# First full version of a fused graph-attention plus three-layer GRU kernel in raw Bass, with batch b+1's attention interleaved into batch b's GRU layers on all five queues

A Trainium2 kernel in raw Bass, reviewed for correctness before it was run.

## The reference

~~~python
import numpy as np
import jax
import jax.numpy as jnp
def _softmax(x, axis=-1):
    return jax.nn.softmax(x, axis=axis)
def _gelu(x):
    return jax.nn.gelu(x, approximate=True)
def _silu(x):
    return jax.nn.silu(x)
def _sigmoid(x):
    return jax.nn.sigmoid(x)
def _layernorm(x, axis=-1, eps=1e-05):
    m = jnp.mean(x, axis=axis, keepdims=True)
    v = jnp.var(x, axis=axis, keepdims=True)
    return (x - m) / jnp.sqrt(v + eps)
def _scatter_add(tgt, idx, src, axis=0):
    return tgt.at[idx].add(src)
def _segment_sum(src, seg, n):
    return jax.ops.segment_sum(src, seg, n)
kernel_name = 'mk_adj_preln_d2_adj_r2_1f0bf1'
def setup_inputs(seed: int=0):
    np.random.seed(seed)
    _w = jnp.asarray
    def _rec_inputs():
        import jax
        import jax.numpy as jnp
        _gk = jax.random.key(seed)
        x = -0.0002928 + 1 * jax.random.normal(jax.random.fold_in(_gk, 1), (8, 1024, 128), jnp.float32)
        _a = jax.random.bernoulli(jax.random.fold_in(_gk, 2), 0.00195312, (8, 1024, 1024))
        adj = _a.astype(jnp.int32)
        return (x, adj)
    x, adj = _rec_inputs()
    def _L0_gnn_setup():
        import jax, jax.numpy as jnp
        import numpy as np
        B, N, F_IN, F_OUT = (16, 512, 128, 128)
        ALPHA = 0.2
        NEG_BIG = -9000000000000000.0
        key = jax.random.key(seed)
        k1, k2, k3, k4 = jax.random.split(key, 4)
        h = jax.random.normal(k1, (B, N, F_IN), dtype=jnp.float32)
        adj = jax.random.randint(k2, (B, N, N), 0, 2, dtype=jnp.int32)
        def xavier(k, shape, gain=1.414):
            fan_in, fan_out = (shape[0], shape[1])
            bound = gain * np.sqrt(6.0 / (fan_in + fan_out))
            return jax.random.uniform(k, shape, dtype=jnp.float32, minval=-bound, maxval=bound)
        W = xavier(k3, (F_IN, F_OUT))
        a = xavier(k4, (2 * F_OUT, 1))
        return {'h': h, 'adj': adj, 'W': W, 'a': a}
    _L0_gnn_all = _L0_gnn_setup()
    _L0_gnn_in = {k: v for k, v in _L0_gnn_all.items() if k in ('W', 'a')}
    del _L0_gnn_all
    def _L1_gnn_setup():
        import jax, jax.numpy as jnp
        import numpy as np
        OUT = 128
        NUM_LAYERS = 3
        def _gru_cell(inp, h, w_ih, w_hh, b_ih, b_hh):
            gi = inp @ w_ih.T + b_ih
            gh = h @ w_hh.T + b_hh
            i_r, i_z, i_n = jnp.split(gi, 3, axis=-1)
            h_r, h_z, h_n = jnp.split(gh, 3, axis=-1)
            r = jax.nn.sigmoid(i_r + h_r)
            z = jax.nn.sigmoid(i_z + h_z)
            n = jnp.tanh(i_n + r * h_n)
            return (1.0 - z) * n + z * h
        key = jax.random.key(seed)
        ks = jax.random.split(key, 8)
        B, N, D = (32, 256, 128)
        x = jax.random.normal(ks[0], (B, N, D), dtype=jnp.float32)
        adj = jax.random.randint(ks[1], (B, N, N), 0, 2, dtype=jnp.int32)
        s = 1.0 / np.sqrt(OUT)
        weight = jax.random.uniform(ks[2], (NUM_LAYERS, OUT, OUT), jnp.float32, -s, s)
        w_ih = jax.random.uniform(ks[3], (3 * OUT, OUT), jnp.float32, -s, s)
        w_hh = jax.random.uniform(ks[4], (3 * OUT, OUT), jnp.float32, -s, s)
        b_ih = jax.random.uniform(ks[5], (3 * OUT,), jnp.float32, -s, s)
        b_hh = jax.random.uniform(ks[6], (3 * OUT,), jnp.float32, -s, s)
        return {'x': x, 'adj': adj, 'weight': weight, 'w_ih': w_ih, 'w_hh': w_hh, 'b_ih': b_ih, 'b_hh': b_hh}
    _L1_gnn_all = _L1_gnn_setup()
    _L1_gnn_in = {k: v for k, v in _L1_gnn_all.items() if k in ('weight', 'w_ih', 'w_hh', 'b_ih', 'b_hh')}
    del _L1_gnn_all
    return {'x': x, 'adj': adj, 'L0_gnn_W': _L0_gnn_in['W'], 'L0_gnn_a': _L0_gnn_in['a'], 'L1_gnn_weight': _L1_gnn_in['weight'], 'L1_gnn_w_ih': _L1_gnn_in['w_ih'], 'L1_gnn_w_hh': _L1_gnn_in['w_hh'], 'L1_gnn_b_ih': _L1_gnn_in['b_ih'], 'L1_gnn_b_hh': _L1_gnn_in['b_hh']}
def reference(x, adj, L0_gnn_W, L0_gnn_a, L1_gnn_weight, L1_gnn_w_ih, L1_gnn_w_hh, L1_gnn_b_ih, L1_gnn_b_hh):
    import jax
    import jax.numpy as jnp
    def _L0_gnn_ref(h, adj, W, a):
        import jax, jax.numpy as jnp
        import numpy as np
        B, N, F_IN, F_OUT = (16, 512, 128, 128)
        ALPHA = 0.2
        NEG_BIG = -9000000000000000.0
        Wh = jnp.matmul(h, W)
        a1 = a[:F_OUT, 0]
        a2 = a[F_OUT:, 0]
        e_i = jnp.einsum('bnf,f->bn', Wh, a1)
        e_j = jnp.einsum('bnf,f->bn', Wh, a2)
        e = e_i[:, :, None] + e_j[:, None, :]
        e = jnp.where(e > 0, e, ALPHA * e)
        e = jnp.where(adj > 0, e, NEG_BIG)
        attention = jax.nn.softmax(e, axis=2)
        h_prime = jnp.matmul(attention, Wh)
        return jax.nn.elu(h_prime)
    def _L1_gnn_ref(x, adj, weight, w_ih, w_hh, b_ih, b_hh):
        import jax, jax.numpy as jnp
        import numpy as np
        OUT = 128
        NUM_LAYERS = 3
        def _gru_cell(inp, h, w_ih, w_hh, b_ih, b_hh):
            gi = inp @ w_ih.T + b_ih
            gh = h @ w_hh.T + b_hh
            i_r, i_z, i_n = jnp.split(gi, 3, axis=-1)
            h_r, h_z, h_n = jnp.split(gh, 3, axis=-1)
            r = jax.nn.sigmoid(i_r + h_r)
            z = jax.nn.sigmoid(i_z + h_z)
            n = jnp.tanh(i_n + r * h_n)
            return (1.0 - z) * n + z * h
        A = (adj != 0).astype(x.dtype)
        h = x
        L = weight.shape[0]
        for i in range(L):
            m = jnp.einsum('bnd,de->bne', h, weight[i])
            aggr = jnp.einsum('bst,bsd->btd', A, m)
            h = _gru_cell(aggr, h, w_ih, w_hh, b_ih, b_hh)
        return h
    h = jnp.maximum(_layernorm(x, axis=-1), 0.0)
    x = x + _L0_gnn_ref(h, adj, L0_gnn_W, L0_gnn_a)
    h = jnp.maximum(_layernorm(x, axis=-1), 0.0)
    x = x + _L1_gnn_ref(h, adj, L1_gnn_weight, L1_gnn_w_ih, L1_gnn_w_hh, L1_gnn_b_ih, L1_gnn_b_hh)
    return x
_drawn_inputs = setup_inputs
def setup_inputs(seed=0):
    import zlib
    import numpy as np
    out = dict(_drawn_inputs(seed))
    spreads = {}
    factors = {'L1_gnn_b_hh': 3.17}
    for name, (base, spread) in spreads.items():
        noise = np.random.default_rng([zlib.crc32(name.encode()), seed]).standard_normal(out[name].shape)
        drawn = base * np.exp(spread * noise) if base else spread * noise
        out[name] = jnp.asarray(drawn.astype(out[name].dtype))
    for name, factor in factors.items():
        out[name] = (out[name] * factor).astype(out[name].dtype)
    return out
~~~

## The kernel

A first version; none has passed the check yet.

The kernel computes both pre-norm residual blocks in one pass: a GAT layer with masked softmax, then a three-step gated graph network. Layer weights are folded into the GRU input weights at setup. While the GRU layers of batch b run, the attention tiles of batch b+1 are slotted between them as "positions", so TensorE, ScalarE, VectorE and GpSimd all stay occupied. Adjacency products use a hi/lo float32r split to keep precision, and two PSUM banks rotate through a fixed job list.

~~~python
from contextlib import ExitStack
import concourse.bass as bass
from concourse import mybir
F32 = mybir.dt.float32
F32R = mybir.dt.float32r
I32 = mybir.dt.int32
ALU = mybir.AluOpType
ACT = mybir.ActivationFunctionType
P = 128
SLOPE = 0.2
NEG_BIG = -9000000000000000.0
LN_EPS = 1e-5
FLT_BIG = 3.0e38
def gat_gru_kernel(nc, x, adj, gat_w, gat_a, layer_w, w_ih, w_hh, b_ih, b_hh, out):
    B, N, F = x.shape
    L = layer_w.shape[0]
    T = N // P
    HALF = N // 2
    TH = T // 2
    assert F == P and HALF == 512 and L == 3 and B % 2 == 0 and B >= 4
    QS = 2 * L
    QH = 2 * (L - 1)
    U = 3
    TA = 4
    x_v = x.rearrange("b (t p) f -> b p t f", p=P)
    adj_v = adj.rearrange("b (t p) n -> b t p n", p=P)
    out_v = out.rearrange("b (c t p) f -> b c p t f", p=P, c=2)
    with ExitStack() as ctx:
        def sb(name, shape, dt=F32):
            return ctx.enter_context(nc.sbuf_tensor(name, [P, *shape], dt))
        def bank(name):
            return ctx.enter_context(nc.psum_tensor(name, [P, HALF], F32))
        def sem(name):
            return ctx.enter_context(nc.semaphore(name))
        ident = sb("ident", [P])
        minus_half = sb("minus_half", [T])
        w0_in = sb("w0_in", [F])
        rows_in = ctx.enter_context(nc.sbuf_tensor("rows_in", [8, F], F32))
        vec = sb("vec", [8])
        a_in, bih_in, bhh_in = vec[:, 0:2], vec[:, 2:5], vec[:, 5:8]
        a_rep = sb("a_rep", [2 + P])
        whhT = sb("whhT", [3 * F])
        cT = sb("cT", [L, 3 * F])
        wa = sb("wa", [2 + P])
        b_sum = sb("b_sum", [3])
        b_rz = sb("b_rz", [3])
        b_hn = sb("b_hn", [3])
        x_nat = [sb(f"x_nat{i}", [T, F]) for i in range(2)]
        adj_in = [sb(f"adj_in{t}", [N], I32) for t in range(TA)]
        edges = [sb(f"edges{i}", [T, N], F32R) for i in range(2)]
        stats = sb("stats", [T, 6])
        mv = sb("mv", [T, 2])
        rstd = sb("rstd", [T])
        wh = sb("wh", [T, F])
        ej = sb("ej", [N])
        ei = sb("ei", [T, 2])
        neg = [sb(f"neg{i}", [N]) for i in range(2)]
        score = [sb(f"score{i}", [N]) for i in range(U)]
        nmax = sb("nmax", [T])
        rowsum = sb("rowsum", [T])
        rinv = sb("rinv", [T])
        score_setup = score[0]
        probT = sb("probT", [T, HALF])
        xn = probT[:, 0:2, :].rearrange("p a (t f) -> p (a t) f", f=F)
        hT = probT[:, 2:4, :].rearrange("p a n -> p (a n)")
        wl_in, wih_in, whh_in = probT[:, 4, 0:L * F], probT[:, 5, 0:3 * F], probT[:, 6, 0:3 * F]
        wT, wihT = score_setup[:, 0:(1 + L) * F], score_setup[:, (1 + L) * F:(4 + L) * F]
        aggT = sb("aggT", [HALF])
        att = sb("att", [TH, F])
        att_e = sb("att_e", [TH, F])
        x1 = [sb(f"x1_{i}", [T, F]) for i in range(2)]
        stats2 = sb("stats2", [TH, 6])
        mv2 = sb("mv2", [TH, 2])
        rstd2 = sb("rstd2", [TH])
        xn2 = sb("xn2", [TH, F])
        h0_hi = sb("h0_hi", [T, F], F32R)
        h0_lo = sb("h0_lo", [T, F], F32R)
        h0T = sb("h0T", [N])
        h_hi = sb("h_hi", [T, F], F32R)
        h_lo = sb("h_lo", [T, F], F32R)
        hkT = sb("hkT", [N])
        gT = [sb(f"gT{c}", [HALF]) for c in range(2)]
        hnb = [sb(f"hnb{c}", [HALF]) for c in range(2)]
        tr = [sb(f"tr{c}", [HALF]) for c in range(2)]
        tz = [sb(f"tz{c}", [HALF]) for c in range(2)]
        nn = [sb(f"nn{c}", [HALF]) for c in range(2)]
        pre = tr
        dd = [sb(f"dd{c}", [HALF]) for c in range(2)]
        out_sb = [nn[c][:].rearrange("p (t f) -> p t f", f=F) for c in range(2)]
        ps_g = [bank("ps_g0"), bank("ps_g1")]
        ps_hn, ps_r, ps_z, ps_in = bank("ps_hn"), bank("ps_r"), bank("ps_z"), bank("ps_in")
        ps_x = [bank("ps_x0"), bank("ps_x1")]
        ps_t = [ps_hn, ps_r]
        w_loaded, x_loaded = sem("w_loaded"), sem("x_loaded")
        adj_loaded = [sem(f"adj_loaded{t}") for t in range(TA)]
        stored = [sem(f"stored{c}") for c in range(2)]
        const_done, setup_pe, setup_dve = sem("const_done"), sem("setup_pe"), sem("setup_dve")
        stats_done, mv_done, vare_done = sem("stats_done"), sem("mv_done"), sem("vare_done")
        rstd_done, xn_done = sem("rstd_done"), sem("xn_done")
        xnT_ps, hT_done = sem("xnT_ps"), sem("hT_done")
        wh_ps, wh_done, ej_ps, ej_done = sem("wh_ps"), sem("wh_done"), sem("ej_ps"), sem("ej_done")
        ei_ps, ei_done = sem("ei_ps"), sem("ei_done")
        mask01_done, neg_done, edges_done = sem("mask01_done"), sem("neg_done"), sem("edges_done")
        sum_done, leaky_done, max_done = sem("sum_done"), sem("leaky_done"), sem("max_done")
        exp_done, probT_ps = sem("exp_done"), sem("probT_ps")
        probT_act, probT_dve = sem("probT_act"), sem("probT_dve")
        agg_ps, aggT_done, att_ps, rinv_done = sem("agg_ps"), sem("aggT_done"), sem("att_ps"), sem("rinv_done")
        att_done, attmin_done, atte_done = sem("att_done"), sem("attmin_done"), sem("atte_done")
        elu_done, x1_done = sem("elu_done"), sem("x1_done")
        stats2_done, mv2_done, vare2_done = sem("stats2_done"), sem("mv2_done"), sem("vare2_done")
        rstd2_done, xn2_done = sem("rstd2_done"), sem("xn2_done")
        h0_hi_done, h0_lo_done = sem("h0_hi_done"), sem("h0_lo_done")
        h0T_ps, h0T_done = sem("h0T_ps"), sem("h0T_done")
        g_ps, g_done = sem("g_ps"), sem("g_done")
        hn_ps, r_ps, z_ps, in_ps = sem("hn_ps"), sem("r_ps"), sem("z_ps"), sem("in_ps")
        hnb_done, tr_done, tz_done, n_done = sem("hnb_done"), sem("tr_done"), sem("tz_done"), sem("n_done")
        rh_done, pre_done, d_done = sem("rh_done"), sem("pre_done"), sem("d_done")
        zd_done, hk_done = sem("zd_done"), sem("hk_done")
        hk_ps, hi_done, lo_done, out_done = sem("hk_ps"), sem("hi_done"), sem("lo_done"), sem("out_done")
        JOBS = ([("xnT", c, hT_done, 2, c + 1) for c in range(2)]
                + [("wh", c, wh_done, 2, c + 1) for c in range(2)]
                + [("ej", c, ej_done, 2, c + 1) for c in range(2)]
                + [("ei", 0, ei_done, 1, 1)])
        def prob_jobs(t):
            return [("probT", 2 * t, probT_act, T, t + 1), ("probT", 2 * t + 1, probT_dve, T, t + 1)]
        for t in range(T):
            JOBS += prob_jobs(t)
            if t == TH - 1:
                JOBS += [("agg", 0, aggT_done, 2, 1)]
            if t == TH:
                JOBS += [("att", 0, att_done, 2, 1)]
            if t == T - 2:
                JOBS += [("h0T", 0, h0T_done, 2, 1)]
        JOBS += [("agg", 1, aggT_done, 2, 2), ("att", 1, att_done, 2, 2), ("h0T", 1, h0T_done, 2, 2)]
        JOB = {(kind, k): n for n, (kind, k, _, _, _) in enumerate(JOBS)}
        NJ = len(JOBS)
        assert NJ % 2 == 1
        def bank_of(kind, k, par):
            return ps_x[(JOB[kind, k] + par) % 2]
        def adj_count(b, t):
            return b * (16 * T // TA) + 16 * (t // TA + 1)
        def cols(c):
            return slice(c * HALF, (c + 1) * HALF)
        def tile_cols(t):
            return slice(t * P, (t + 1) * P)
        def wait_apart(eng, *waits):
            values = [n if isinstance(n, int) else eng.snap(n) for _, n in waits]
            eng.wait_ge(const_done, 2)
            for (s, _), n in zip(waits, values):
                eng.wait_ge(s, n)
        def run(eng, first, body):
            first()
            with eng.Fori(0, (B - 2) // 2) as i:
                body(i * 2, 0, True, True)
                body(i * 2 + 1, 1, True, True)
            body(B - 2, 0, True, False)
            body(B - 1, 1, False, False)
        block = ctx.enter_context(nc.Block())
        @block.sync
        def _(sp):
            sp.dma_start(x_nat[0][:], x_v[0]).then_inc(x_loaded, 16)
            weights = [(w0_in[:], gat_w), (rows_in[0:2, :], gat_a.rearrange("(k p) o -> k (p o)", p=P)),
                       (wl_in.rearrange("p (l e) -> p l e", l=L), layer_w.rearrange("l d e -> d l e")),
                       (wih_in.rearrange("p (g f) -> p g f", g=3), w_ih.rearrange("(g p) f -> p g f", p=P)),
                       (whh_in.rearrange("p (g f) -> p g f", g=3), w_hh.rearrange("(g p) f -> p g f", p=P)),
                       (rows_in[2:5, :], b_ih.rearrange("(g p) -> g p", p=P)),
                       (rows_in[5:8, :], b_hh.rearrange("(g p) -> g p", p=P))]
            for dst, src in weights:
                sp.dma_start(dst, src).then_inc(w_loaded, 16)
            for t in range(TA):
                sp.dma_start(adj_in[t][:], adj_v[0, t]).then_inc(adj_loaded[t], 16)
            sp.wait_ge(x_loaded, 16)
            sp.dma_start(x_nat[1][:], x_v[1]).then_inc(x_loaded, 16)
            def load_adj(b, t):
                sp.wait_ge(edges_done, b * T + t - TA + 1)
                sp.wait_ge(mask01_done, b * T + t - TA + 1)
                sp.dma_start(adj_in[t % TA][:], adj_v[b, t]).then_inc(adj_loaded[t % TA], 16)
            for t in range(TA, T):
                load_adj(0, t)
            for t in range(TA):
                load_adj(1, t)
            def body(b, par, attend, prepare):
                if prepare:
                    sp.wait_ge(x1_done, b * 2 + 2)
                    sp.wait_ge(x_loaded, b * 16 + 32)
                    sp.dma_start(x_nat[par][:], x_v[b + 2]).then_inc(x_loaded, 16)
                if attend:
                    for t in range(TA, T):
                        load_adj(b + 1, t)
                if prepare:
                    for t in range(TA):
                        load_adj(b + 2, t)
                for c in range(2):
                    sp.wait_ge(out_done, b * 2 + c + 1)
                    sp.dma_start(out_v[b, c], out_sb[c]).then_inc(stored[c], 16)
            run(sp, lambda: None, body)
            for c in range(2):
                sp.wait_ge(stored[c], 16 * B)
        @block.gpsimd
        def _(pool):
            pool.memset(minus_half[:], -0.5)
            pool.memset(ident[:], 0.0).then_inc(const_done, 1)
            pool.wait_ge(const_done, 1)
            pool.affine_select(out=ident[:], in_=ident[:], compare_op=ALU.not_equal, fill=1.0, base=0,
                               pattern=[[-1, P]], channel_multiplier=1).then_inc(const_done, 1)
            pool.wait_ge(const_done, 2)
            def rstd_of(dst, var, k, got, n, added, done):
                wait_apart(pool, (got, n))
                pool.tensor_scalar(dst, var, LN_EPS, 1.0, ALU.add, ALU.mult).then_inc(added, 1)
                pool.wait_ge(added, n)
                pool.tensor_tensor(dst, dst, minus_half[:, 0:k], ALU.pow).then_inc(done, 1)
            def rstd1(b):
                rstd_of(rstd[:], mv[:, :, 1], T, mv_done, b + 1, vare_done, rstd_done)
            def rstd2_half(b, c):
                rstd_of(rstd2[:], mv2[:, :, 1], TH, mv2_done, b * 2 + c + 1, vare2_done, rstd2_done)
            def mask(b, t, first):
                wait_apart(pool, (adj_loaded[t % TA], adj_count(b, t)))
                if not (first and t < 2):
                    wait_apart(pool, (max_done, b * T + t - 1))
                pool.tensor_scalar(neg[t % 2][:], adj_in[t % TA][:], 1.0, 0.0, ALU.min, ALU.max).then_inc(mask01_done, 1)
                wait_apart(pool, (mask01_done, b * T + t + 1))
                pool.tensor_scalar(neg[t % 2][:], neg[t % 2][:], -1.0, -NEG_BIG, ALU.add,
                                   ALU.mult).then_inc(neg_done, 1)
            def h_minus_n(b, l, c):
                src = h0T if l == 0 else hkT
                pool.wait_ge(n_done, b * QS + 2 * l + c + 1)
                pool.tensor_tensor(dd[c][:], src[:, cols(c)], nn[c][:], ALU.subtract).then_inc(d_done, 1)
            def first():
                rstd1(0)
                for t in range(T):
                    mask(0, t, True)
                for c in range(2):
                    rstd2_half(0, c)
                rstd1(1)
            def body(b, par, attend, prepare):
                for l in range(L):
                    if attend:
                        mask(b + 1, 3 * l, False)
                        if 3 * l + 1 < T:
                            mask(b + 1, 3 * l + 1, False)
                    h_minus_n(b, l, 0)
                    h_minus_n(b, l, 1)
                    if attend:
                        if 3 * l + 2 < T:
                            mask(b + 1, 3 * l + 2, False)
                        if l == 1:
                            rstd2_half(b + 1, 0)
                if attend:
                    rstd2_half(b + 1, 1)
                if prepare:
                    rstd1(b + 2)
            run(pool, first, body)
        @block.scalar
        def _(act):
            def hT_half(b, par, c):
                act.wait_ge(xnT_ps, b * 2 + c + 1)
                act.activation(hT[:, cols(c)], bank_of("xnT", c, par)[:], ACT.Relu).then_inc(hT_done, 1)
            def ej_half(b, par, c):
                act.wait_ge(ej_ps, b * 2 + c + 1)
                act.activation(ej[:, cols(c)], bank_of("ej", c, par)[:], ACT.Copy).then_inc(ej_done, 1)
            def add_ei(b, t, first=False):
                act.wait_ge(ej_done, b * 2 + 2)
                act.wait_ge(ei_done, b + 1)
                if not (first and t < U):
                    act.wait_ge(probT_ps, (b * T + t - U + 1) * 2)
                act.activation(score[t % U][:], ej[:], ACT.Identity, bias=ei[:, t, 0:1]).then_inc(sum_done, 1)
            def exp_tile(b, t):
                act.wait_ge(max_done, b * T + t + 1)
                act.activation(score[t % U][:], score[t % U][:], ACT.Exp, bias=nmax[:, t:t + 1], scale=-1.0,
                               accum_out=rowsum[:, t:t + 1]).then_inc(exp_done, 1)
            def probT_tile(b, par, t):
                act.wait_ge(probT_ps, (b * T + t) * 2 + 1)
                act.activation(probT[:, 0:TH, tile_cols(t % TH)],
                               bank_of("probT", 2 * t, par)[:].rearrange("p (j i) -> p j i", j=TH),
                               ACT.Copy).then_inc(probT_act, 1)
            def aggT_half(b, par, c):
                act.wait_ge(agg_ps, b * 2 + c + 1)
                act.activation(aggT[:], bank_of("agg", c, par)[:], ACT.Copy).then_inc(aggT_done, 1)
            def elu_exp(b, c):
                act.wait_ge(attmin_done, b * 2 + c + 1)
                act.activation(att_e[:], att_e[:], ACT.Exp).then_inc(atte_done, 1)
            def h0T_half(b, par, c):
                act.wait_ge(h0T_ps, b * 2 + c + 1)
                act.activation(h0T[:, cols(c)], bank_of("h0T", c, par)[:], ACT.Relu).then_inc(h0T_done, 1)
            def g_half(b, l, c):
                act.wait_ge(g_ps, b * QS + 2 * l + c + 1)
                act.activation(gT[c][:], ps_g[c][:], ACT.Copy).then_inc(g_done, 1)
            def gates(b, l, c):
                n = b * QS + 2 * l + c + 1
                act.wait_ge(hn_ps, n)
                act.activation(hnb[c][:], ps_hn[:], ACT.Identity, bias=b_hn[:, 2:3], scale=0.5).then_inc(hnb_done, 1)
                act.wait_ge(r_ps, n)
                act.activation(tr[c][:], ps_r[:], ACT.Tanh, bias=b_rz[:, 0:1], scale=0.5).then_inc(tr_done, 1)
                act.wait_ge(z_ps, n)
                act.activation(tz[c][:], ps_z[:], ACT.Tanh, bias=b_rz[:, 1:2], scale=0.5).then_inc(tz_done, 1)
            def n_gate(b, l, c):
                if l == 0:
                    act.wait_ge(stored[c], b * 16)
                act.wait_ge(pre_done, b * QS + 2 * l + c + 1)
                act.activation(nn[c][:], pre[c][:], ACT.Tanh, bias=bih_in[:, 2:3]).then_inc(n_done, 1)
            def hi_half(b, l, c):
                act.wait_ge(hk_ps, b * QS + 2 * l + c + 1)
                act.activation(h_hi[:, c * TH:(c + 1) * TH, :], ps_t[c][:].rearrange("p (t f) -> p t f", t=TH),
                               ACT.Copy).then_inc(hi_done, 1)
            def position(b, par, t, first=False):
                if t + 1 < T:
                    add_ei(b, t + 1, first)
                if t >= 1:
                    probT_tile(b, par, t - 1)
                if t < T:
                    exp_tile(b, t)
                if t == TH:
                    aggT_half(b, par, 0)
                if t == TH + 1:
                    elu_exp(b, 0)
                if t == T - 1:
                    h0T_half(b, par, 0)
                if t == T:
                    aggT_half(b, par, 1)
                    elu_exp(b, 1)
                    h0T_half(b, par, 1)
            def prepare_batch(b, par, first=False):
                hT_half(b, par, 0)
                hT_half(b, par, 1)
                ej_half(b, par, 0)
                ej_half(b, par, 1)
                add_ei(b, 0, first)
            def first():
                act.wait_ge(setup_dve, 9)
                prepare_batch(0, 0, True)
                for t in range(T + 1):
                    position(0, 0, t, True)
                prepare_batch(1, 1)
            def body(b, par, attend, prepare):
                for l in range(L):
                    if attend:
                        position(b + 1, 1 - par, 3 * l)
                    if l > 0:
                        hi_half(b, l - 1, 1)
                    g_half(b, l, 0)
                    g_half(b, l, 1)
                    gates(b, l, 0)
                    if attend:
                        position(b + 1, 1 - par, 3 * l + 1)
                    n_gate(b, l, 0)
                    gates(b, l, 1)
                    n_gate(b, l, 1)
                    if attend and l < L - 1:
                        position(b + 1, 1 - par, 3 * l + 2)
                    if l < L - 1:
                        hi_half(b, l, 0)
                if attend:
                    position(b + 1, 1 - par, T)
                if prepare:
                    prepare_batch(b + 2, par)
            run(act, first, body)
        @block.vector
        def _(dve):
            def setup():
                dve.wait_ge(setup_pe, 1)
                dve.tensor_copy(vec[:], ps_in[:, 0:8]).then_inc(setup_dve, 1)
                dve.wait_ge(setup_dve, 1)
                dve.tensor_copy(a_rep[:, 0:2], a_in[:, 0:1].broadcast_to([P, 2])).then_inc(setup_dve, 1)
                dve.tensor_copy(a_rep[:, 2:2 + P], a_in[:, 1:2].broadcast_to([P, P])).then_inc(setup_dve, 1)
                dve.tensor_tensor(b_sum[:], bih_in, bhh_in, ALU.add).then_inc(setup_dve, 1)
                dve.tensor_scalar(b_hn[:], bhh_in, 0.5, None, ALU.mult).then_inc(setup_dve, 1)
                dve.wait_ge(setup_pe, 2)
                dve.tensor_copy(wT, ps_g[0][:]).then_inc(setup_dve, 1)
                dve.wait_ge(setup_pe, 3)
                dve.tensor_copy(wihT, ps_g[1][:, 0:3 * F]).then_inc(setup_dve, 1)
                dve.wait_ge(setup_pe, 4)
                dve.tensor_copy(whhT[:], ps_hn[:, 0:3 * F]).then_inc(setup_dve, 1)
                dve.wait_ge(setup_dve, 4)
                dve.tensor_scalar(b_rz[:], b_sum[:], 0.5, None, ALU.mult).then_inc(setup_dve, 1)
                for l, bk in enumerate((ps_r, ps_z, ps_in)):
                    dve.wait_ge(setup_pe, 5 + l)
                    dve.tensor_copy(cT[:, l, :], bk[:, 0:3 * F]).then_inc(setup_dve, 1)
                dve.wait_ge(setup_pe, 8)
                dve.tensor_copy(wa[:], ps_g[0][:, 0:2 + P]).then_inc(setup_dve, 1)
            def norm1(b, par):
                dve.wait_ge(x_loaded, b * 16 + 16)
                for t in range(T):
                    last = dve.bn_stats(stats[:, t, :], x_nat[par][:, t, :])
                last.then_inc(stats_done, 1)
                wait_apart(dve, (stats_done, b + 1))
                for t in range(T):
                    last = dve.bn_aggr(mv[:, t, :], stats[:, t, :])
                last.then_inc(mv_done, 1)
            def norm1_apply(b, par, first=False):
                dve.wait_ge(rstd_done, b + 1)
                if not first:
                    dve.wait_ge(agg_ps, b * 2)
                for t in range(T):
                    last = dve.tensor_scalar(xn[:, t, :], x_nat[par][:, t, :], mv[:, t, 0:1], rstd[:, t:t + 1],
                                             ALU.subtract, ALU.mult)
                last.then_inc(xn_done, 1)
            def wh_half(b, par, c):
                dve.wait_ge(wh_ps, b * 2 + c + 1)
                dve.tensor_copy(wh[:, c * TH:(c + 1) * TH, :],
                                bank_of("wh", c, par)[:].rearrange("p (t f) -> p t f", t=TH)).then_inc(wh_done, 1)
            def ei_copy(b, par):
                dve.wait_ge(ei_ps, b + 1)
                dve.tensor_copy(ei[:], bank_of("ei", 0, par)[:, 0:2 * T].rearrange("p (t k) -> p t k", k=2)
                                ).then_inc(ei_done, 1)
            def scores(b, par, t):
                u = score[t % U]
                dve.wait_ge(sum_done, b * T + t + 1)
                dve.scalar_tensor_tensor(u[:], u[:], SLOPE, u[:], ALU.mult, ALU.max).then_inc(leaky_done, 1)
                dve.wait_ge(adj_loaded[t % TA], adj_count(b, t))
                dve.tensor_scalar(edges[par][:, t, :], adj_in[t % TA][:], 0.0, None, ALU.not_equal).then_inc(edges_done, 1)
                wait_apart(dve, (leaky_done, b * T + t + 1), (neg_done, b * T + t + 1))
                dve.tensor_tensor_reduce(u[:], u[:], neg[t % 2][:], -1.0, FLT_BIG, ALU.add, ALU.min,
                                         nmax[:, t:t + 1]).then_inc(max_done, 1)
            def probT_tile(b, par, t):
                dve.wait_ge(probT_ps, (b * T + t) * 2 + 2)
                dve.tensor_copy(probT[:, TH:T, tile_cols(t % TH)],
                                bank_of("probT", 2 * t + 1, par)[:].rearrange("p (j i) -> p j i", j=TH)
                                ).then_inc(probT_dve, 1)
            def att_half(b, par, c):
                n = b * 2 + c + 1
                ts = slice(c * TH, (c + 1) * TH)
                dve.wait_ge(exp_done, b * T + (c + 1) * TH)
                dve.reciprocal(rinv[:, ts], rowsum[:, ts]).then_inc(rinv_done, 1)
                dve.wait_ge(rinv_done, n)
                dve.wait_ge(att_ps, n)
                for t in range(TH):
                    last = dve.tensor_scalar(att[:, t, :], bank_of("att", c, par)[:, tile_cols(t)],
                                             rinv[:, c * TH + t:c * TH + t + 1], None, ALU.mult)
                last.then_inc(att_done, 1)
                dve.wait_ge(att_done, n)
                dve.tensor_scalar(att_e[:], att[:], 0.0, None, ALU.min).then_inc(attmin_done, 1)
            def x1_half(b, par, c):
                n = b * 2 + c + 1
                ts = slice(c * TH, (c + 1) * TH)
                dve.wait_ge(atte_done, n)
                dve.scalar_tensor_tensor(att[:], att[:], 0.0, att_e[:], ALU.max, ALU.add).then_inc(elu_done, 1)
                dve.wait_ge(elu_done, n)
                dve.scalar_tensor_tensor(x1[par][:, ts, :], att[:], -1.0, x_nat[par][:, ts, :], ALU.add,
                                         ALU.add).then_inc(x1_done, 1)
                dve.wait_ge(x1_done, n)
                for t in range(TH):
                    last = dve.bn_stats(stats2[:, t, :], x1[par][:, c * TH + t, :])
                last.then_inc(stats2_done, 1)
                wait_apart(dve, (stats2_done, n))
                for t in range(TH):
                    last = dve.bn_aggr(mv2[:, t, :], stats2[:, t, :])
                last.then_inc(mv2_done, 1)
            def norm2_half(b, par, c):
                n = b * 2 + c + 1
                ts = slice(c * TH, (c + 1) * TH)
                dve.wait_ge(rstd2_done, n)
                if c == 1:
                    dve.wait_ge(h0T_ps, n - 1)
                for t in range(TH):
                    last = dve.tensor_scalar(xn2[:, t, :], x1[par][:, c * TH + t, :], mv2[:, t, 0:1],
                                             rstd2[:, t:t + 1], ALU.subtract, ALU.mult)
                last.then_inc(xn2_done, 1)
                dve.wait_ge(xn2_done, n)
                dve.tensor_scalar(h0_hi[:, ts, :], xn2[:], 0.0, None, ALU.max).then_inc(h0_hi_done, 1)
                dve.wait_ge(h0_hi_done, n)
                dve.scalar_tensor_tensor(h0_lo[:, ts, :], xn2[:], 0.0, h0_hi[:, ts, :], ALU.max,
                                         ALU.subtract).then_inc(h0_lo_done, 1)
            def n_input(b, l, c):
                n = b * QS + 2 * l + c + 1
                dve.wait_ge(tr_done, n)
                dve.scalar_tensor_tensor(pre[c][:], tr[c][:], 1.0, hnb[c][:], ALU.add, ALU.mult).then_inc(rh_done, 1)
                dve.wait_ge(rh_done, n)
                dve.wait_ge(in_ps, n)
                dve.tensor_tensor(pre[c][:], pre[c][:], ps_in[:], ALU.add).then_inc(pre_done, 1)
            def new_h(b, l, c):
                n = b * QS + 2 * l + c + 1
                dve.wait_ge(tz_done, n)
                dve.wait_ge(d_done, n)
                dve.scalar_tensor_tensor(dd[c][:], tz[c][:], 1.0, dd[c][:], ALU.add, ALU.mult).then_inc(zd_done, 1)
                dve.wait_ge(zd_done, n)
                dve.scalar_tensor_tensor(hkT[:, cols(c)], dd[c][:], 0.5, nn[c][:], ALU.mult,
                                         ALU.add).then_inc(hk_done, 1)
            def lo_half(b, l, c):
                ts = slice(c * TH, (c + 1) * TH)
                dve.wait_ge(hi_done, b * QH + 2 * l + c + 1)
                dve.tensor_tensor(h_lo[:, ts, :], ps_t[c][:].rearrange("p (t f) -> p t f", t=TH), h_hi[:, ts, :],
                                  ALU.subtract).then_inc(lo_done, 1)
            def out_half(b, par, c):
                dve.wait_ge(hk_ps, b * QS + 2 * (L - 1) + c + 1)
                dve.tensor_tensor(out_sb[c], ps_t[c][:].rearrange("p (t f) -> p t f", t=TH),
                                  x1[par][:, c * TH:(c + 1) * TH, :], ALU.add).then_inc(out_done, 1)
            def position(b, par, t):
                if t < T:
                    scores(b, par, t)
                if t >= 1:
                    probT_tile(b, par, t - 1)
                if t == TH + 1:
                    att_half(b, par, 0)
                if t == TH + 2:
                    x1_half(b, par, 0)
                if t == T - 1:
                    norm2_half(b, par, 0)
                if t == T:
                    att_half(b, par, 1)
                    x1_half(b, par, 1)
            def prepare_batch(b, par):
                wh_half(b, par, 0)
                wh_half(b, par, 1)
                ei_copy(b, par)
            def first():
                setup()
                norm1(0, 0)
                norm1_apply(0, 0, True)
                prepare_batch(0, 0)
                for t in range(T + 1):
                    position(0, 0, t)
                norm1(1, 1)
                norm2_half(0, 0, 1)
                norm1_apply(1, 1)
                prepare_batch(1, 1)
            def body(b, par, attend, prepare):
                for l in range(L):
                    if attend:
                        position(b + 1, 1 - par, 3 * l)
                    if l > 0:
                        lo_half(b, l - 1, 1)
                    n_input(b, l, 0)
                    if attend:
                        position(b + 1, 1 - par, 3 * l + 1)
                    new_h(b, l, 0)
                    n_input(b, l, 1)
                    new_h(b, l, 1)
                    if attend and l < L - 1:
                        position(b + 1, 1 - par, 3 * l + 2)
                    if l < L - 1:
                        lo_half(b, l, 0)
                out_half(b, par, 0)
                out_half(b, par, 1)
                if attend:
                    position(b + 1, 1 - par, T)
                if prepare:
                    norm1(b + 2, par)
                if attend:
                    norm2_half(b + 1, 1 - par, 1)
                if prepare:
                    norm1_apply(b + 2, par)
                    prepare_batch(b + 2, par)
            run(dve, first, body)
        @block.tensor
        def _(pe):
            def setup():
                pe.wait_ge(w_loaded, 16 * 7)
                pe.wait_ge(const_done, 2)
                pe.transpose(ps_in[:, 0:8], rows_in[:], ident[0:8, 0:8]).then_inc(setup_pe, 1)
                pe.transpose(ps_g[0][:, 0:P], w0_in[:], ident[:])
                for l in range(L):
                    last = pe.transpose(ps_g[0][:, tile_cols(1 + l)], wl_in[:, tile_cols(l)], ident[:])
                last.then_inc(setup_pe, 1)
                for src, bk in ((wih_in, ps_g[1]), (whh_in, ps_hn)):
                    for g in range(3):
                        last = pe.transpose(bk[:, tile_cols(g)], src[:, tile_cols(g)], ident[:])
                    last.then_inc(setup_pe, 1)
                pe.wait_ge(setup_dve, 7)
                for l, bk in enumerate((ps_r, ps_z, ps_in)):
                    pe.matmul(bk[:, 0:3 * F], wT[:, tile_cols(1 + l)], wihT, start=True, stop=True).then_inc(setup_pe, 1)
                pe.matmul(ps_g[0][:, 0:2 + P], wT[:, 0:F], a_rep[:], start=True, stop=True).then_inc(setup_pe, 1)
                pe.wait_ge(setup_dve, 13)
            def bank_free(kind, k, b, first=False):
                n = JOB[kind, k] - 2
                if n >= 0:
                    _, _, s, per, count = JOBS[n]
                    pe.wait_ge(s, b * per + count)
                elif not first:
                    _, _, s, per, count = JOBS[n + NJ]
                    pe.wait_ge(s, (b - 1) * per + count)
            def transposes(dst, src_tiles, done):
                for t, src in enumerate(src_tiles):
                    last = pe.transpose(dst[:, tile_cols(t)], src, ident[:])
                last.then_inc(done, 1)
            def prepare_batch(b, par, first=False):
                pe.wait_ge(xn_done, b + 1)
                for c in range(2):
                    bank_free("xnT", c, b, first)
                    transposes(bank_of("xnT", c, par), [xn[:, c * TH + t, :] for t in range(TH)], xnT_ps)
                for c in range(2):
                    bank_free("wh", c, b)
                    pe.wait_ge(hT_done, b * 2 + c + 1)
                    for t in range(TH):
                        last = pe.matmul(bank_of("wh", c, par)[:, tile_cols(t)], hT[:, tile_cols(c * TH + t)],
                                         w0_in[:], start=True, stop=True)
                    last.then_inc(wh_ps, 1)
                for c in range(2):
                    bank_free("ej", c, b)
                    pe.matmul(bank_of("ej", c, par)[:], wa[:, 2:2 + P], hT[:, cols(c)], start=True,
                              stop=True).then_inc(ej_ps, 1)
                bank_free("ei", 0, b)
                for t in range(T):
                    last = pe.matmul(bank_of("ei", 0, par)[:, 2 * t:2 * t + 2], hT[:, tile_cols(t)], wa[:, 0:2],
                                     start=True, stop=True)
                last.then_inc(ei_ps, 1)
            def probT_tile(b, par, t):
                pe.wait_ge(exp_done, b * T + t + 1)
                for k in range(2):
                    bank_free("probT", 2 * t + k, b)
                    transposes(bank_of("probT", 2 * t + k, par),
                               [score[t % U][:, tile_cols(k * TH + j)] for j in range(TH)], probT_ps)
            def agg_half(b, par, c):
                bank_free("agg", c, b)
                pe.wait_ge(probT_act, b * T + (c + 1) * TH)
                pe.wait_ge(probT_dve, b * T + (c + 1) * TH)
                for j in range(T):
                    last = pe.matmul(bank_of("agg", c, par)[:], wh[:, j, :], probT[:, j, :], start=(j == 0),
                                     stop=(j == T - 1))
                last.then_inc(agg_ps, 1)
            def att_half(b, par, c):
                bank_free("att", c, b)
                pe.wait_ge(aggT_done, b * 2 + c + 1)
                transposes(bank_of("att", c, par), [aggT[:, tile_cols(t)] for t in range(TH)], att_ps)
            def h0T_half(b, par, c):
                bank_free("h0T", c, b)
                pe.wait_ge(xn2_done, b * 2 + c + 1)
                transposes(bank_of("h0T", c, par), [xn2[:, t, :] for t in range(TH)], h0T_ps)
            def position(b, par, t):
                if t >= 1:
                    probT_tile(b, par, t - 1)
                if t == TH:
                    agg_half(b, par, 0)
                if t == TH + 1:
                    att_half(b, par, 0)
                if t == T - 1:
                    h0T_half(b, par, 0)
                if t == T:
                    agg_half(b, par, 1)
                    att_half(b, par, 1)
            def neighbours(b, par, l, k):
                if l == 0:
                    hi, lo = h0_hi, h0_lo
                    pe.wait_ge(h0_lo_done, b * 2 + k + 1)
                else:
                    hi, lo = h_hi, h_lo
                    pe.wait_ge(lo_done, b * QH + 2 * (l - 1) + k + 1)
                for c in range(2):
                    for s in range(k * TH, (k + 1) * TH):
                        for part in (hi, lo):
                            last = pe.matmul(ps_g[c][:], part[:, s, :], edges[par][:, s, cols(c)],
                                             start=(s == 0 and part is hi), stop=(s == T - 1 and part is lo))
                    if k == 1:
                        last.then_inc(g_ps, 1)
            def gates(b, l, c):
                n = b * QS + 2 * l + c + 1
                h = (h0T if l == 0 else hkT)[:, cols(c)]
                if l == 0:
                    pe.wait_ge(h0T_done, b * 2 + c + 1)
                    if c == 0:
                        pe.wait_ge(out_done, b * 2)
                if c == 1:
                    pe.wait_ge(hnb_done, n - 1)
                pe.matmul(ps_hn[:], whhT[:, 2 * F:3 * F], h, start=True, stop=True).then_inc(hn_ps, 1)
                for g, (bk, free, done) in enumerate(((ps_r, tr_done, r_ps), (ps_z, tz_done, z_ps))):
                    if c == 1:
                        pe.wait_ge(free, n - 1)
                    pe.matmul(bk[:], whhT[:, g * F:(g + 1) * F], h, start=True, stop=False)
                    if g == 0:
                        pe.wait_ge(g_done, n)
                    pe.matmul(bk[:], cT[:, l, g * F:(g + 1) * F], gT[c][:], start=False, stop=True).then_inc(done, 1)
                if c == 1:
                    pe.wait_ge(pre_done, n - 1)
                pe.matmul(ps_in[:], cT[:, l, 2 * F:3 * F], gT[c][:], start=True, stop=True).then_inc(in_ps, 1)
            def h_back(b, l, c):
                n = b * QS + 2 * l + c + 1
                pe.wait_ge(hk_done, n)
                if c == 0:
                    pe.wait_ge(hnb_done, n + 1)
                transposes(ps_t[c], [hkT[:, tile_cols(c * TH + t)] for t in range(TH)], hk_ps)
            def first():
                setup()
                prepare_batch(0, 0, True)
                for t in range(T + 1):
                    position(0, 0, t)
                h0T_half(0, 0, 1)
                prepare_batch(1, 1)
            def body(b, par, attend, prepare):
                for l in range(L):
                    neighbours(b, par, l, 0)
                    if attend:
                        position(b + 1, 1 - par, 3 * l)
                    if l > 0:
                        h_back(b, l - 1, 1)
                    neighbours(b, par, l, 1)
                    gates(b, l, 0)
                    if attend:
                        position(b + 1, 1 - par, 3 * l + 1)
                    gates(b, l, 1)
                    if attend and l < L - 1:
                        position(b + 1, 1 - par, 3 * l + 2)
                    h_back(b, l, 0)
                h_back(b, L - 1, 1)
                if attend:
                    position(b + 1, 1 - par, T)
                    h0T_half(b + 1, 1 - par, 1)
                if prepare:
                    prepare_batch(b + 2, par)
            run(pe, first, body)
_INS = ["x", "adj", "L0_gnn_W", "L0_gnn_a", "L1_gnn_weight", "L1_gnn_w_ih", "L1_gnn_w_hh", "L1_gnn_b_ih",
        "L1_gnn_b_hh"]
def kernel(**inputs):
    import numpy as _np
    import concourse.bacc as _bacc
    from concourse import mybir as _mybir
    from concourse.bass_utils import run_bass_kernel_spmd as _run
    nc = _bacc.Bacc("TRN2", target_bir_lowering=False, num_devices=1)
    arrays, args = {}, []
    for name in _INS:
        a = _np.ascontiguousarray(inputs[name])
        arrays[f"in_{name}"] = a
        args.append(nc.dram_tensor(f"in_{name}", a.shape, _mybir.dt.from_np(a.dtype), kind="ExternalInput").ap())
    shape = arrays["in_x"].shape
    args.append(nc.dram_tensor("out_0", shape, _mybir.dt.float32, kind="ExternalOutput").ap())
    gat_gru_kernel(nc, *args)
    r = _run(nc, [arrays], core_ids=[0])
    return r.results[0]["out_0"]
~~~

## The check

The check is the build for the chip, then a run in the instruction-level simulator with its race detector on. The run must end, and the outputs must be finite and agree with the reference within bounds. The ways it can end:

A. it passes
B. a data race: two accesses to the same memory (SBUF, PSUM or DRAM) that nothing orders, a PSUM bank conflict among them
C. a semaphore race: a wait that different increments can meet, or an increment or clear that is not ordered with a wait and can change what the wait sees
D. deadlock or hang: instructions wait on each other for ever, whether the build finds the cycle, the simulator stops, or the run times out
E. NaN or inf turns up in an output or on the way
F. wrong values: finite, but they differ from the reference by more than the check allows
G. a read of memory that was never written or still holds another tile's data, or an access out of bounds
H. the build refuses the kernel: no space, an operand or instruction that the hardware rules do not allow, or a check of the builder such as low-precision accumulation
I. the chip stops the program with an error

## The review, before the run

**Space.** The SBUF tensors sum to about 210,100 bytes per partition against roughly 212,990 usable, which is tight but fits. PSUM uses exactly eight banks. About 71 semaphores are taken.

**Rotating banks `ps_x`.** `JOBS` has 7 + 16 + 6 = 29 entries, an odd number, so `(JOB + par) % 2` alternates across batches. TensorE issues in the same order as the list. `bank_free` waits for the evacuation two jobs back. Safe.

**Shared SBUF.**
- `probT` holds weights, `xn` and `hT`. `norm1_apply` waits `agg_ps >= 2b`, and the `probT` copies wait for transposes queued behind every `hT` reader.
- `score[t % U]` looks short across a batch edge, since 8 is not a multiple of 3. `add_ei` also waits `ei_done`, which VectorE raises only after `ei_ps`, and TensorE produces `ei_ps` only after the previous batch's last transpose. Closed.
- `neg`, `adj_in` and `xn2` have explicit release waits. `edges[par]` is released through the `sum_done` chain.
- `nn`, reused as `out_sb`, is guarded by `act.wait_ge(stored[c], b * 16)`.

**DMA counts.** `adj_count` gives 32b + 16(t//4 + 1), with one load in flight per slot. `x_loaded` is serialised. `w_loaded` is only waited at its total, 112.

**GRU banks.** `ps_hn` and `ps_r` double as `ps_t`. The waits on `hk_done`, `hnb_done n+1`, `lo_done` and `out_done` cover the reuse.

**Numerics.** The score is stored negated and Exp uses scale -1 with `nmax`. A row with no edges gives exp(0) everywhere, hence uniform weights as in the reference. The tanh forms of sigmoid are right.

**Prologue order.** In `first()`, GpSimd does all eight masks before `rstd2_half(0, c)`. VectorE reaches `x1_half(0, 0)` in position 6 with no mask outstanding that waits for a later maximum. It completes.

**Loop order, the least trusted place.** GpSimd's order in `body(b)` for batch b+1 is:
- l=0: masks 0 and 1, two `h_minus_n`, mask 2;
- l=1: masks 3 and 4, two `h_minus_n`, mask 5, then `if l == 1: rstd2_half(b + 1, 0)`;
- l=2: masks 6 and 7.

`rstd2_half(b + 1, 0)` waits for `mv2_done >= 2(b+1) + 1`. For b = 0 that is 3. The prologue leaves `mv2_done` at 2, from `x1_half(0, 0)` and `x1_half(0, 1)`. The third increment is the last `bn_aggr` of `x1_half(1, 0)`.

VectorE runs that half under `if t == TH + 2`, which is position 6, the first position of l=2. In `position`, `scores(b, par, t)` comes first. `scores` for tile 6 waits through `wait_apart(dve, (leaky_done, ...), (neg_done, b*T+t+1))`. For batch 1 that is `neg_done >= 15`.

By then GpSimd has done 8 masks for batch 0 and tiles 0 to 5 of batch 1, so `neg_done` is 14. Mask 6 would supply the fifteenth, but it sits behind the blocked `rstd2_half` on the same in-order queue. VectorE waits for GpSimd's mask 6, and GpSimd waits for VectorE's `mv2_done`.

No other engine increments either semaphore, so no timing can avoid the cycle. ScalarE then stalls in `exp_tile(1, 6)` on `max_done`, TensorE stalls behind ScalarE and VectorE, and the sync queue stalls on `edges_done` and `out_done`.

Every wait before that point in `body(0)` resolves. Masks 3, 4 and 5 need max of tiles 1, 2 and 3, all issued earlier on VectorE. The `h_minus_n` of l=0 and l=1 get their `n_done`. The run therefore reaches the cycle in the first trip of the loop.

A repair must put `rstd2_half(b + 1, 0)` after masks 6 and 7, yet before `h_minus_n(b, 2, 0)`. Placed after both l=2 `h_minus_n`, it would block `norm2_half` in VectorE's position 7. That position precedes `n_input(b, 2, 1)`, which the second `h_minus_n` needs.

Remaining risk: a builder rule on GpSimd `pow` or int32-to-float32r output, or a race reported in the prologue. No unordered pair was found there.

Chances: A 2, B 3, C 1, D 88, E 1, F 1, G 1, H 3, I 0.

Forecast: D

## The result

The version deadlocked.

~~~text
DeadlockException: Deadlock detected!
simulate(): machine quiescent with 47 timeline(s) still parked — deadlock:
  core 0 I-1085: parked on DeviceAcquire { device: Engine { engine: Activation, component: WAIT_STAGE }, role: OTHER, parts: DeviceParts { mask: 65535, mode: 0 } }
  core 0 I-1085: parked on SemWait { wait: SyncWait { sync_type: semaphore, id: 129, ant_name: Some("max_done"), wait_mode: sem_ge_reg, wait_value: None, wait_reg: Some("Activation_tmp_1082") }, receive_overhead_ns: 8 }
  core 0 I-1087: parked on DeviceAcquire { device: Engine { engine: Activation, component: WAIT_STAGE }, role: OTHER, parts: DeviceParts { mask: 65535, mode: 0 } }
  core 0 I-1089: parked on DeviceAcquire { device: Engine { engine: Activation, component: WAIT_STAGE }, role: OTHER, parts: DeviceParts { mask: 65535, mode: 0 } }
  core 0 I-2049: parked on SemWait { wait: SyncWait { sync_type: semaphore, id: 125, ant_name: Some("neg_done"), wait_mode: sem_ge_reg, wait_value: None, wait_reg: Some("DVE_tmp_2040") }, receive_overhead_ns: 7 }
  core 0 I-3375: parked on DeviceAcquire { device: Engine { engine: PE, component: WAIT_STAGE }, role: OTHER, parts: DeviceParts { mask: 65535, mode: 0 } }
  core 0 I-3375: parked on SemWait { wait: SyncWait { sync_type: semaphore, id: 169, ant_name: Some("lo_done"), wait_mode: sem_ge_reg, wait_value: None, wait_reg: Some("PE_tmp_3372") }, receive_overhead_ns: 29 }
  core 0 I-3376: parked on DeviceAcquire { device: Engine { engine: PE, component: WAIT_STAGE }, role: OTHER, parts: DeviceParts { mask: 65535, mode: 0 } }
  core 0 I-3377: parked on DeviceAcquire { device: Engine { engine: PE, component: WAIT_STAGE }, role: OTHER, parts: DeviceParts { mask: 65535, mode: 0 } }
  core 0 I-3378: parked on DeviceAcquire { device: Engine { engine: PE, component: WAIT_STAGE }, role: OTHER, parts: DeviceParts { mask: 65535, mode: 0 } }
  core 0 I-3379: parked on DeviceAcquire { device: Engine { engine: PE, component: WAIT_STAGE }, role: OTHER, parts: DeviceParts { mask: 65535, mode: 0 } }
  core 0 I-3380: parked on DeviceAcquire { device: Engine { engine: PE, component: WAIT_STAGE }, role: OTHER, parts: DeviceParts { mask: 65535, mode: 0 } }
  core 0 I-3381: parked on DeviceAcquire { device: Engine { engine: PE, component: WAIT_STAGE }, role: OTHER, parts: DeviceParts { mask: 65535, mode: 0 } }
  core 0 I-3382: parked on DeviceAcquire { device: Engine { engine: PE, component: WAIT_STAGE }, role: OTHER, parts: DeviceParts { mask: 65535, mode: 0 } }
  core 0 I-3386: parked on DeviceA
~~~

## The repair

A later version passed the same check. Against the failing version:

~~~diff
--- before.py
+++ after.py
@@ -144,10 +144,12 @@
         def tile_cols(t):
             return slice(t * P, (t + 1) * P)
         def wait_apart(eng, *waits):
-            values = [n if isinstance(n, int) else eng.snap(n) for _, n in waits]
+            regs = count_regs[eng.engine]
+            for reg, (_, n) in zip(regs, waits):
+                eng.reg_mov(reg, n)
             eng.wait_ge(const_done, 2)
-            for (s, _), n in zip(waits, values):
-                eng.wait_ge(s, n)
+            for reg, (s, _) in zip(regs, waits):
+                eng.wait_ge(s, reg)
         def run(eng, first, body):
             first()
             with eng.Fori(0, (B - 2) // 2) as i:
@@ -155,6 +157,8 @@
                 body(i * 2 + 1, 1, True, True)
             body(B - 2, 0, True, False)
             body(B - 1, 1, False, False)
+        count_regs = {e.engine: [e.alloc_register(f"{k}_count{i}") for i in range(2)]
+                      for k, e in (("dve", nc.vector), ("pool", nc.gpsimd))}
         block = ctx.enter_context(nc.Block())
         @block.sync
         def _(sp):
@@ -214,9 +218,10 @@
             def rstd2_half(b, c):
                 rstd_of(rstd2[:], mv2[:, :, 1], TH, mv2_done, b * 2 + c + 1, vare2_done, rstd2_done)
             def mask(b, t, first):
-                wait_apart(pool, (adj_loaded[t % TA], adj_count(b, t)))
+                waits = [(adj_loaded[t % TA], adj_count(b, t))]
                 if not (first and t < 2):
-                    wait_apart(pool, (max_done, b * T + t - 1))
+                    waits += [(max_done, b * T + t - 1)]
+                wait_apart(pool, *waits)
                 pool.tensor_scalar(neg[t % 2][:], adj_in[t % TA][:], 1.0, 0.0, ALU.min, ALU.max).then_inc(mask01_done, 1)
                 wait_apart(pool, (mask01_done, b * T + t + 1))
                 pool.tensor_scalar(neg[t % 2][:], neg[t % 2][:], -1.0, -NEG_BIG, ALU.add,
@@ -238,13 +243,13 @@
                         mask(b + 1, 3 * l, False)
                         if 3 * l + 1 < T:
                             mask(b + 1, 3 * l + 1, False)
+                        if l == L - 1:
+                            rstd2_half(b + 1, 0)
                     h_minus_n(b, l, 0)
                     h_minus_n(b, l, 1)
                     if attend:
                         if 3 * l + 2 < T:
                             mask(b + 1, 3 * l + 2, False)
-                        if l == 1:
-                            rstd2_half(b + 1, 0)
                 if attend:
                     rstd2_half(b + 1, 1)
                 if prepare:
~~~

## Which parts matter

Each of these was run through the same check:

- the repair without its part at lines 147 to 150 (from `values = [n if isinstance(n, int) else eng.snap(n) for _, n in waits]`) of the failing version: passed the check
- the repair without its part at lines 217 to 219 (from `wait_apart(pool, (adj_loaded[t % TA], adj_count(b, t)))`) of the failing version: passed the check
- only the part of the repair at lines 158 to 158 (from `block = ctx.enter_context(nc.Block())`) of the failing version: deadlocked, as before
- only the part of the repair at lines 217 to 219 (from `wait_apart(pool, (adj_loaded[t % TA], adj_count(b, t)))`) of the failing version: deadlocked, as before
- only the part of the repair at lines 241 to 241 (from `h_minus_n(b, l, 0)`) of the failing version: deadlocked, as before
- only the part of the repair at lines 246 to 247 (from `if l == 1:`) of the failing version: deadlocked, as before

## Why

**The fault.** GpSimd and VectorE each run in order, and their orders conflict. It shows in `body(0)`, where b + 1 = 1.

- **GpSimd:** at the end of l = 1 it issues `if l == 1:` `rstd2_half(b + 1, 0)`. Only afterwards, at the start of l = 2, does it issue `mask(b + 1, 3 * l, False)`, which is mask 6.
- **VectorE:** at the start of l = 2 it runs position 6. There `scores(b, par, t)` for tile 6 comes first, and `x1_half(b, par, 0)` follows under `if t == TH + 2`.

`rstd2_half(1, 0)` waits for `mv2_done` to reach 1 * 2 + 0 + 1 = 3. The prologue leaves it at 2, and the third increment belongs to `x1_half(1, 0)`.

`scores` for tile 6 waits for `neg_done` to reach 8 + 6 + 1 = 15. GpSimd has finished eight masks of batch 0 and masks 0 to 5 of batch 1, which makes 14. The fifteenth is mask 6. Each engine therefore waits for an increment queued behind the other's blocked instruction.

**The message.**
- VectorE is parked on `neg_done`, as counted.
- Activation is parked on `max_done`. `exp_tile(1, 6)` needs 15, which the blocked `scores` call would supply.
- PE is parked on `lo_done`. This fits `neighbours(0, 0, 2, 1)`, which needs 4. The fourth increment is `lo_half(0, 1, 1)`, and VectorE issues that after position 6.

The printed text is cut off before any GpSimd entry, and it gives no wait values. The tile number and GpSimd's wait come from counting the code.

**What cures it.** The repair deletes the call at l = 1 and puts it under `if l == L - 1:`, after masks 6 and 7 and before `h_minus_n(b, l, 0)`.

In that order mask 6 waits on VectorE for the maximum of tile 4 and mask 7 for that of tile 5, both issued earlier by VectorE. `scores` for tile 6 proceeds, `x1_half(1, 0)` raises `mv2_done` to 3, and `rstd2_half(1, 0)` runs. `norm2_half(1, 0)` in position 7 then finds `rstd2_done` at 3. This removes the cycle and does not merely silence the check.

**Why each half of the move fails alone.** Both were run, and both deadlocked.
- Adding the new call leaves the old one at l = 1, so the same cycle remains.
- Deleting the old call leaves no `rstd2_half(1, 0)` at all. By count, `norm2_half(1, 0)` then waits for `rstd2_done` to reach 3 while it stands at 2. GpSimd's next `rstd2_half`, for half 1, needs `mv2_done` 4, which VectorE raises only in position 8. Where that run parked is not shown.

**What has nothing to do with it.**
- The rewrite of `wait_apart` from `eng.snap` to `reg_mov`: the repair passed without it.
- Merging the two waits in `mask`: the repair passed without it, and alone it deadlocked.
- The `count_regs` allocation: alone it deadlocked. It only serves the new `wait_apart`.

**Not settled.** The move by itself, without all the other parts, was not run. Nothing shows why the register handling was changed.

## On a chip

It would hang on a chip too: the two waits need each other's later increments on in-order queues, whatever the timing. This rests on the code and on the Trainium skill's "Debugging Trainium Hangs", which names an unsatisfiable set of semaphore waits as a cause of kernel hangs. No chip run is shown.

## The review in hindsight

The forecast was right. The deciding step was to write GpSimd's order for the whole of `body(b)` beside VectorE's order inside `position`, and then to count both semaphores: `mv2_done` 2 against 3, `neg_done` 14 against 15. The visible waits on `max_done`, `neg_done` and `lo_done` agree with it, and the repair moved the call to the place the review named.

Two details were wrong or too strong. The review says "the sync queue stalls on `edges_done` and `out_done`". In `scores` the edges for tile 6 are issued before the `neg_done` wait, so `edges_done` reaches 15. `load_adj(2, 2)` needs 15 of both semaphores, so by count the queue stops at `mask01_done`, which stands at 14.

It also says a repair "must put" the call "after masks 6 and 7". By count, after mask 6 and before mask 7 would also break the cycle (not run).

The upper limit was right, but it was argued only for a place after both `h_minus_n` calls. By count, a place between the two would fail as well (not run): ScalarE's `h0T_half` in position 7 depends on `norm2_half(1, 0)` and stands ahead of `n_gate(0, 2, 0)`, which the first `h_minus_n` needs.

## What to carry to other kernels

When work for the next batch is interleaved into the current one, write the in-order list of each pair of engines that wait on each other, and check that every wait's increment is queued ahead of anything depending on that wait, directly or through other engines. Look hardest where a small reduction result is requested between two pieces of a pipelined stream, and count the semaphore values for the first loop trip. To move such a call, both delete it at the old place and insert it at the new one: here each edit alone deadlocked.
